# A change to a kernel

A Trainium2 kernel in raw Bass. Each change is traced through the code before it is run; then its result is given, and at the end why.

## The inputs

From the reference program:

~~~python
kernel_name = 'mk_conv_seq_d2_conv_nhwc512_r4_3c9ce2'
~~~

The reference program's inputs, by name, type and shape:

~~~text
x: float32 [4, 32, 32, 128]
L0_conv_attn_mask: float32 [16, 64, 64]
L0_conv_norm1_g: float32 [128]
L0_conv_norm1_b: float32 [128]
L0_conv_qkv_w: float32 [384, 128]
L0_conv_qkv_b: float32 [384]
L0_conv_proj_w: float32 [128, 128]
L0_conv_proj_b: float32 [128]
L0_conv_norm2_g: float32 [128]
L0_conv_norm2_b: float32 [128]
L0_conv_fc1_w: float32 [1024, 128]
L0_conv_fc1_b: float32 [1024]
L0_conv_fc2_w: float32 [128, 512]
L0_conv_fc2_b: float32 [128]
L1_conv_Wq: float32 [128, 16]
L1_conv_bq: float32 [16]
L1_conv_Wk: float32 [128, 16]
L1_conv_bk: float32 [16]
L1_conv_Wv: float32 [128, 128]
L1_conv_bv: float32 [128]
L1_conv_gamma: float32 [1]
~~~

## The kernel

This version passes the check below. Parts that the changes do not touch are left out, as marked.

~~~python
from contextlib import ExitStack
import concourse.bass as bass
import numpy as np
from concourse import mybir
F32 = mybir.dt.float32
F16 = mybir.dt.float16
BF16 = mybir.dt.bfloat16
ALU = mybir.AluOpType
ACT = mybir.ActivationFunctionType
AX = mybir.AxisListType
B, H, W, DIM = 4, 32, 32, 128
WIN, SHIFT = 8, 4
HEADS, HD = 16, 8
NWIN = (H // WIN) * (W // WIN)
WTOK = WIN * WIN
PAIRS = NWIN * B // 2
TOK = B * H * W
CHUNK = 512
CHUNKS = TOK // CHUNK
TPC = CHUNK // 128
HIDDEN = 4 * DIM
HBLK = HIDDEN // 128
# ... lines 23 to 26 left out
WSCALE = 64.0
MSCALE = 256.0
RSCALE = 1024.0
ROWS = 32
HP = HEADS // 2
MAXROW = 3 * HD
def at(start, size):
    return bass.ds(start, size)
def build(nc, t):
    ctx = ExitStack()
    with ctx:
        def sb(name, shape, dt=F32):
            return ctx.enter_context(nc.sbuf_tensor(name, shape, dt))
        def sem(name):
            return ctx.enter_context(nc.semaphore(name))
        qkv_w = sb("qkv_w", [128, 3 * DIM])
        qkv_b = sb("qkv_b", [33, 3 * DIM])
        g1b1 = sb("g1b1", [128, 4])
        gains = sb("gains", [128, 4])
        w_scaled = sb("w_scaled", [128, 2 * HIDDEN])
        b_sum = sb("b_sum", [33, 3 * DIM])
        qkv_w16 = sb("qkv_w16", [128, 2, 3 * DIM], F16)
        qkv_b16 = sb("qkv_b16", [33, 3 * DIM], F16)
        sel33 = sb("sel33", [33, 128], F16)
        rope = sb("rope", [128, 2, 2, HD])
        ident = sb("ident", [128, 128])
        ident16 = sb("ident16", [128, 128], F16)
        identb = sb("identb", [128, 128], BF16)
        proj_w = sb("proj_w", [128, DIM])
        proj_ws = sb("proj_ws", [128, DIM])
        proj_w16 = sb("proj_w16", [128, 2, DIM], F16)
        proj_b = sb("proj_b", [128, DIM])
        fc1_w = sb("fc1_w", [128, 2 * HIDDEN])
        fc1_w16 = sb("fc1_w16", [128, 2, 2 * HIDDEN], F16)
        fc1_b = sb("fc1_b", [128, 2 * HBLK])
        fc1_bias = sb("fc1_bias", [128, 2 * HBLK])
        fc2_w = sb("fc2_w", [128, HBLK, DIM])
        fc2_ws = sb("fc2_ws", [128, HBLK, DIM])
        cols = sb("cols", [128, 4])
        fg_w = sb("fg_w", [128, 2, 64])
        fg_b = sb("fg_b", [64, 4])
        wv = sb("wv", [128, DIM])
        ln_const = sb("ln_const", [128, 3, TPC])
        ones = sb("ones", [128, 128])
        mask_f = sb("mask_f", [128, 2, NWIN, WTOK])
        mask16 = sb("mask16", [128, 3, 2, NWIN, WTOK], BF16)
        mask_max = sb("mask_max", [128, 1])
        mask_any = sb("mask_any", [128, 1])
        x_all = sb("x_all", [128, PAIRS, DIM])
        a_all = sb("a_all", [128, PAIRS, 2, HP, HD])
        until_mlp = ExitStack()
        xn_all = until_mlp.enter_context(nc.sbuf_tensor("xn_all", [128, PAIRS, 2, 128], F16))
        v_hi = until_mlp.enter_context(nc.sbuf_tensor("v_hi", [128, 2, HP, 2, 2, HD + 1], F16))
        v_lo = until_mlp.enter_context(nc.sbuf_tensor("v_lo", [128, 2, HP, 2, 2, HD + 1], F16))
        q_rows = until_mlp.enter_context(nc.sbuf_tensor("q_rows", [128, 2, HEADS, ROWS], F16))
        k_rows = until_mlp.enter_context(nc.sbuf_tensor("k_rows", [128, 2, HEADS, ROWS], F16))
        k_t = until_mlp.enter_context(nc.sbuf_tensor("k_t", [128, 2, 4, 4, 128], F16))
        ps = ctx.enter_context(nc.psum_tensor("ps", [128, 8, 512], F32))
        const_loaded = sem("const_loaded")
        qkv_loaded = sem("qkv_loaded")
        mask_loaded = sem("mask_loaded")
        attn_loaded = sem("attn_loaded")
        rest_loaded = sem("rest_loaded")
        x_loaded = [sem(f"x_loaded{c}") for c in range(CHUNKS)]
        rows_set = sem("rows_set")
        v_set = sem("v_set")
        gains_ready = sem("gains_ready")
        qkv_w_scaled = sem("qkv_w_scaled")
        qkv_w_hi = sem("qkv_w_hi")
        qkv_w_lo = sem("qkv_w_lo")
        qkv_b_sum = sem("qkv_b_sum")
        qkv_b_ready = sem("qkv_b_ready")
        proj_w_scaled = sem("proj_w_scaled")
        proj_w_hi = sem("proj_w_hi")
        proj_w_lo = sem("proj_w_lo")
        mask_hi = sem("mask_hi")
        mask_rest = sem("mask_rest")
        mask_mid = sem("mask_mid")
        mask_lo = sem("mask_lo")
        mask_top = sem("mask_top")
        mask_known = sem("mask_known")
# ... lines 108 to 113 left out
        ln_stats = sem("ln_stats")
        ln_pool = sem("ln_pool")
        ln_rstd = sem("ln_rstd")
        ln_norm = sem("ln_norm")
        ln_hi = sem("ln_hi")
        ln_lo = sem("ln_lo")
        ln_turned = sem("ln_turned")
        ln_ready = sem("ln_ready")
# ... lines 122 to 142 left out
        plo_done = sem("plo_done")
# ... lines 144 to 146 left out
        def wait(eng, s, value):
            if not isinstance(value, int) or value > 0:
                eng.wait_ge(s, value)
# ... lines 150 to 331 stand in the diff
            q_t = tmp("q_t", [128, 2, 4, 128], F16)
            q_t2 = tmp("q_t2", [128, 2, 4, 128], F16)
            mx = tmp("mx", [128, 2, HEADS])
            e_buf = tmp("e_buf", [128, 2, HEADS, WTOK])
            p_hi = tmp("p_hi", [128, 2, HEADS, WTOK], F16)
            p_lo = tmp("p_lo", [128, 2, HEADS, WTOK], F16)
            rec = tmp("rec", [128, 2, HP, 2])
            S_BANK, ST_BANK, QKV_BANK, T1_BANK, T2_BANK, PV_BANK = 0, 2, 4, 5, 6, 7
            qkv_ps = ps[:, QKV_BANK, :]
            v_ps = ps[:, T2_BANK, 256:256 + DIM]
            t1_ps = ps[:, T1_BANK, :].bitcast(F16).rearrange("p (a c q) -> p a c q", a=2, c=4)
            t2_ps = ps[:, T2_BANK, 0:256].bitcast(F16).rearrange("p (c q) -> p c q", c=4)
# ... lines 344 to 352 stand in the diff
                for n in range(LOOP_TO, LAST + 1):
                    body(n, n // 2, n % 2)
            def valid(n, lag):
                return not isinstance(n, int) or 0 <= n - lag < PAIRS
            def turned_keys(copy, u, groups):
                for j in groups:
# ... lines 359 to 368 stand in the diff
                    pe.wait_ge(mask_hi, 1)
                    pe.wait_ge(mask_known, 1)
                    pe.wait_ge(v_set, 4)
                    pe.wait_ge(rows_set, 4)
                    def project(out, i, cols):
                        for n, (xs, ws) in enumerate(((0, 0), (0, 1), (1, 0))):
                            pe.matmul(out, xn_all[:, at(i, 1), xs, :].rearrange("p a q -> p (a q)"),
# ... lines 376 to 390 left out
                    def turn(out, rows):
                        for c in range(4):
                            last = pe.transpose(out[:, c, :], rows[:, 4 * c:4 * c + 4, :].rearrange("p h r -> p (h r)"),
                                                ident16[:])
                        return last
                    def body(n, it, u, parts):
                        v = 1 - u
                        def queries(buf, par):
                            return lambda h, e: buf[:, par, h // 4, 64 * e:64 * e + 64]
                        def keys(par):
# ... lines 401 to 406 stand in the diff
                            wait(pe, ka_ready, n + 1)
                            wait(pe, max_done, n)
                            scores(S_BANK, queries(q_t, u), keys(u), it, 0, parts).then_inc(s_done, 1)
                        if valid(n, 1):
                            wait(pe, q2_ready, n)
                            wait(pe, exp_done, n - 1)
                            scores(ST_BANK, keys(v), queries(q_t2, v), it if u else it - 1, 1, parts).then_inc(st_done, 1)
                        if valid(n, -1):
# ... lines 415 to 418 left out
                            turn(t1_ps[:, 1], k_rows[:, v]).then_inc(t1_done, 1)
                        if isinstance(n, int) and n == PAIRS + 1:
                            pe.wait_ge(rest_loaded, 16 * len(REST))
                            for k in range(2 * HBLK):
                                last = pe.matmul(qkv_ps[:, k:k + 1], fc1_w[:, 128 * k:128 * k + 128], g1b1[:, 3:4],
                                                 start=True, stop=True)
                            last.then_inc(fc1_b_sum, 1)
                        if valid(n, 3):
                            wait(pe, plo_done, n - 2)
                            wait(pe, norm_done, n - 3)
                            for hp in range(HP):
                                out = pv_ps[:, hp].rearrange("p e r d -> p (e r d)")
                                for k, (p, w) in enumerate(((p_hi, v_hi), (p_hi, v_lo), (p_lo, v_hi))):
                                    last = pe.matmul(out, p[:, v, 2 * hp:2 * hp + 2, :].rearrange("p h q -> p (h q)"),
                                                     w[:, v, hp].rearrange("p e r d -> p (e r d)"),
                                                     start=(k == 0 and hp == 0), stop=(k == 2), skip_group_check=True)
                            last.then_inc(pv_done, 1)
                        if valid(n, 1):
                            wait(pe, vlo_done, n - 1)
                            wait(pe, q2_ready, n)
                            project(v_ps, n - 1, slice(2 * DIM, 3 * DIM)).then_inc(v_done, 1)
                        if valid(n, 0):
                            wait(pe, mlo_done, n + 1)
                            wait(pe, q2_ready, n)
                            turn(t2_ps, q_rows[:, u]).then_inc(t2_done, 1)
# ... lines 444 to 454 stand in the diff
                        if valid(n, -2):
                            dve.wait_ge(qk_done, n + 3)
                            wait(dve, r_done, n + 1)
                            x = qkv_ps[:, 0:2 * DIM].rearrange("p (a h d) -> p a h d", a=2, h=HEADS)
                            for dst, k in ((ta, 0), (tb, 1)):
                                last = dve.tensor_tensor(dst[:, u], x,
                                                         rope[:, k].unsqueeze(2).broadcast_to([128, 2, HEADS, HD]), ALU.mult)
                            last.then_inc(rope_done, 1)
                        if valid(n, 0):
                            dve.wait_ge(s_done, n + 1)
                            dve.tensor_reduce(mx[:, u, :], ps[:, S_BANK:S_BANK + 2, :].rearrange("p b (h k) -> p (b h) k", h=8),
                                              AX.X, ALU.max).then_inc(max_done, 1)
# ... lines 467 to 469 left out
                            dve.tensor_scalar(hi, mx[:, u, :], -1.0 / MSCALE, None, ALU.mult).then_inc(mhi_done, 1)
                            dve.wait_ge(mhi_done, n + 1)
                            dve.scalar_tensor_tensor(out=lo, in0=mx[:, u, :], scalar=-1.0 / MSCALE, in1=hi,
                                                     op0=ALU.mult, op1=ALU.subtract).then_inc(mlo_done, 1)
                        if valid(n, 2):
                            dve.wait_ge(vhi_done, n - 1)
                            for e in range(2):
                                rows = slice(64 * e, 64 * e + 64)
# ... lines 478 to 485 left out
                        if valid(n, 3):
                            i = n - 3
                            dve.wait_ge(pv_done, n - 2)
                            for r in range(2):
                                rows = slice(64 * r, 64 * r + 64)
# ... lines 491 to 493 left out
                            for r in range(2):
                                rows = slice(64 * r, 64 * r + 64)
                                last = dve.tensor_tensor(
                                    a_all[rows, at(i, 1)].rearrange("p a e h d -> p h (a e) d"),
# ... lines 498 to 510 stand in the diff
                            act.wait_ge(st_done, n)
                            wait(act, plo_done, n - 2)
                            act.activation(e_buf[:, v], ps[:, ST_BANK:ST_BANK + 2, :].rearrange("p b (h q) -> p (b h) q", h=8),
                                           ACT.Exp).then_inc(exp_done, 1)
                        if valid(n, -1):
                            act.wait_ge(qt_ready, n + 2)
                            turned_keys(copy, v, (2, 3)).then_inc(ka_ready, 1)
                        if valid(n, 0):
                            act.wait_ge(t2_done, n + 1)
                            copy(q_t2[:, u], t2_ps).then_inc(q2_ready, 1)
                        if valid(n, 1):
                            act.wait_ge(v_done, n)
                            wait(act, pv_done, n - 2)
                            for e in range(2):
                                rows = slice(64 * e, 64 * e + 64)
# ... lines 526 to 528 left out
                        if valid(n, -2):
                            act.wait_ge(r_done, n + 3)
                            copy(q_rows[:, u, :, 0:16].rearrange("p h (r d) -> p h r d", r=2),
                                 rot[:, u, 0].unsqueeze(2).broadcast_to([128, HEADS, 2, HD]))
                            copy(k_rows[:, u].rearrange("p h (r d) -> p h r d", d=HD)[:, :, 0:3:2, :],
                                 rot[:, u, 1].unsqueeze(2).broadcast_to([128, HEADS, 2, HD])).then_inc(hi_done, 1)
                        if valid(n, 1):
# ... lines 536 to 544 stand in the diff
                        if valid(n, -1):
                            pool.wait_ge(hi_done, n + 2)
                            pool.tensor_tensor(q_rows[:, v, :, 16:24], rot[:, v, 0], q_rows[:, v, :, 0:8], ALU.subtract)
                            pool.memset(q_rows[:, v, :, MAXROW:MAXROW + 2], 0.0)
                            pool.tensor_tensor(k_rows[:, v, :, 8:16], rot[:, v, 1], k_rows[:, v, :, 0:8], ALU.subtract)\
                                .then_inc(lo_done, 1)
                        if valid(n, -2):
                            pool.wait_ge(rope_done, n + 3)
                            wait(pool, hi_done, n + 1)
                            pool.tensor_tensor(
                                rot[:, u].rearrange("p a h (s d) -> p (a h) s d", s=2),
                                ta[:, u].rearrange("p a h (s d) -> p (a h) s d", s=2),
                                tb[:, u].rearrange("p a h (s d) -> p (a h) s d", s=2)[:, :, ::-1, :], ALU.add)\
                                .then_inc(r_done, 1)
# ... lines 559 to 565 stand in the diff
        a_lo = sem("a_lo")
        a_turned = sem("a_turned")
# ... lines 568 to 586 left out
        with ExitStack() as st:
            def tmp(name, shape, dt=F32):
                return st.enter_context(nc.sbuf_tensor(name, shape, dt))
# ... lines 590 to 594 left out
            stats = tmp("stats2", [128, 2, TPC, 6])
            mv = tmp("mv2", [128, 2, TPC, 2])
            veps = tmp("veps2", [128, 2, TPC])
            rstd = tmp("rstd2", [128, 2, TPC])
            nmean = tmp("nmean2", [128, 2, TPC])
            nmr = tmp("nmr2", [128, 2, TPC])
# ... lines 601 to 609 left out
            def steps(eng, body, weights=lambda: None):
                body(-1, 1)
                weights()
                for c in range(0, 2):
                    body(c, c % 2)
                with eng.Fori(1, CHUNKS // 2 - 1) as it:
                    for u in range(2):
                        body(it * 2 + u, u)
                for c in range(CHUNKS - 2, CHUNKS + 2):
                    body(c, c % 2)
            def valid(c, lag):
                return not isinstance(c, int) or 0 <= c - lag < CHUNKS
            with nc.Block() as block:
                @block.gpsimd
                def _(pool):
                    pool.wait_ge(norm_done, PAIRS)
                    def body(c, u):
                        v = 1 - u
                        if valid(c, 0):
                            pool.wait_ge(l2_stats, c * 2 + 2)
                            wait(pool, l2_norm, c - 1)
                            pool.tensor_tensor(veps[:, u, :], mv[:, u, :, 1], ln_const[:, 1, :], ALU.add).then_inc(l2_pool, 1)
                            pool.tensor_tensor(nmean[:, u, :], mv[:, u, :, 0], ln_const[:, 2, :], ALU.mult).then_inc(l2_pool, 1)
                            pool.wait_ge(l2_pool, c * 3 + 2)
                            pool.tensor_tensor(rstd[:, u, :], veps[:, u, :], ln_const[:, 0, :], ALU.pow).then_inc(l2_pool, 1)
                            pool.wait_ge(l2_pool, c * 3 + 3)
                            pool.tensor_tensor(nmr[:, u, :], nmean[:, u, :], rstd[:, u, :], ALU.mult).then_inc(l2_rstd, 1)
                        if valid(c, -1):
                            pool.wait_ge(a_hi, c + 2)
                            wait(pool, a_turned, c)
                            pool.tensor_tensor(al[:, v].rearrange("p t d -> p (t d)"),
                                               a_all[:, at(c * TPC + TPC, TPC)].rearrange("p t e h d -> p (t e h d)"),
                                               ah[:, v].rearrange("p t d -> p (t d)"), ALU.subtract).then_inc(a_lo, 1)
                        if valid(c, 0):
                            pool.wait_ge(l2_hi, c + 1)
                            wait(pool, l2_turned, c - 1)
                            pool.tensor_tensor(yl[:, u, :], yn[:, u, :], yh[:, u, :], ALU.subtract).then_inc(l2_lo, 1)
                        if valid(c, -1):
                            wait(pool, x1_ready, c)
                            pool.tensor_tensor(xb[:, v], x_all[:, at(c * TPC + TPC, TPC)],
                                               proj_b[:].unsqueeze(1).broadcast_to([128, TPC, DIM]), ALU.add).then_inc(xb_ready, 1)
                    def weights():
                        pool.wait_ge(fc1_w_hi, 1)
                        pool.tensor_tensor(fc1_w16[:, 1, :], w_scaled[:], fc1_w16[:, 0, :], ALU.subtract).then_inc(fc1_w_lo, 1)
                    steps(pool, body, weights)
                @block.tensor
                def _(pe):
                    pe.wait_ge(norm_done, PAIRS)
                    pe.wait_ge(proj_w_lo, 1)
# ... lines 659 to 724 left out
                def _(dve):
                    def hidden(b, k):
# ... lines 727 to 729 left out
                        dve.scalar_tensor_tensor(out=hid[:, k % 2, :], in0=ps[:, UP_BANK[k % 2], :],
                                                 scalar=fc1_bias[:, k:k + 1], in1=sg[:, k % 2, :], op0=ALU.add,
                                                 op1=ALU.mult).then_inc(h_done, 1)
                    def body(c, u):
                        v = 1 - u
                        if valid(c, 0):
# ... lines 736 to 738 left out
                            dve.scalar_tensor_tensor(out=x1[:, u].rearrange("p t q -> p (t q)"), in0=ps[:, PRJ_BANK, :],
                                                     scalar=1.0 / WSCALE, in1=xb[:, u].rearrange("p t q -> p (t q)"),
                                                     op0=ALU.mult, op1=ALU.add).then_inc(x1_ready, 1)
# ... lines 742 to 783 left out
                def _(act):
                    act.wait_ge(norm_done, PAIRS)
                    def gate(b, k):
                        act.wait_ge(gate_done, b * HBLK + k + 1)
                        wait(act, h_done, b * HBLK + k - 1)
                        act.activation(sg[:, k % 2, :], ps[:, GATE_BANK[k % 2], :], ACT.Silu,
                                       bias=fc1_bias[:, HBLK + k:HBLK + k + 1], scale=1.0 / WSCALE).then_inc(silu_done, 1)
                    def body(c, u):
                        v = 1 - u
                        if valid(c, 2):
                            act.wait_ge(mlp_done, c - 1)
                            act.activation(x2_all[:, :, at(c * 2 - 4, 2), :],
                                           ps[:, OUT_BANK, :].rearrange("p (w b q) -> p b w q", w=2, b=B),
                                           ACT.Identity, bias=cols[:, 0:1], scale=1.0).then_inc(x2_done, 1)
                        if valid(c, 1):
                            gate(c - 1, 0)
                            gate(c - 1, 1)
                        if valid(c, -1):
                            wait(act, a_turned, c)
                            wait(act, a_lo, c)
                            act.activation(ah[:, v].rearrange("p t d -> p (t d)"),
                                           a_all[:, at(c * TPC + TPC, TPC)].rearrange("p t e h d -> p (t e h d)"), ACT.Copy)\
                                .then_inc(a_hi, 1)
                        if valid(c, 1):
                            gate(c - 1, 2)
                        if valid(c, 0):
                            act.wait_ge(l2_norm, c + 1)
                            wait(act, l2_turned, c - 1)
                            act.activation(yh[:, u, :], yn[:, u, :], ACT.Copy).then_inc(l2_hi, 1)
                        if valid(c, 1):
                            gate(c - 1, 3)
                    def weights():
                        act.activation(w_scaled[:], fc1_w[:], ACT.Identity, bias=0.0, scale=gains[:, 2:3])\
                            .then_inc(fc1_w_scaled, 1)
                        act.wait_ge(fc1_w_scaled, 1)
                        act.wait_ge(fc1_b_ready, 2)
                        act.activation(fc1_w16[:, 0, :], w_scaled[:], ACT.Copy).then_inc(fc1_w_hi, 1)
                        act.activation(fc2_ws[:].rearrange("p k d -> p (k d)"), fc2_w[:].rearrange("p k d -> p (k d)"), ACT.Copy,
                                       scale=1.0 / WSCALE).then_inc(fc2_w_ready, 1)
                    steps(act, body, weights)
# ... lines 824 to 850 left out
            def tmp(name, shape, dt=F32):
                return st.enter_context(nc.sbuf_tensor(name, shape, dt))
# ... lines 853 to 876 left out
            def steps(eng, body):
                body(-1, -1, 1, False, True)
                with eng.Fori(0, (B - 2) // 2) as it:
                    for u in range(2):
                        body(it * 2 + u, it, u, True, True)
                body(B - 2, B // 2 - 1, 0, True, True)
                body(B - 1, B // 2 - 1, 1, True, False)
            with nc.Block() as block:
                @block.gpsimd
                def _(pool):
                    for k, (rows, value) in enumerate(((f_rows[64:128], 0.0), (g_rows[64:128], 0.0), (mh[:], 0.0),
                                                       (g_rows[64:65], MSCALE), (g_rows[96:97], 1.0))):
                        wait(pool, pads_set, k)
                        pool.memset(rows, value).then_inc(pads_set, 1)
                    def fixed_place(b, u):
                        pool.tensor_copy(xs[:, u], x2_all[:, at(b, 1)].rearrange("p a w q -> p (a w q)")).then_inc(xs_ready, 1)
                    def body(b, half, u, cur, nxt):
                        if not cur:
                            pool.wait_ge(pads_set, 5)
                            pool.wait_ge(x2_done, CHUNKS)
                            for k in range(2):
                                fixed_place(k, k)
                            return
                        if not isinstance(b, int) or b + 2 < B:
                            pool.wait_ge(xg_done, b + 1)
                            fixed_place(b + 2, u)
                    steps(pool, body)
# ... lines 904 to 1064 left out
                def _(sp):
                    for u in range(2):
                        sp.sem_inc(stored[u], 32)
                    def body(b, half, u, cur, nxt):
                        if cur:
                            for k in range(2):
                                sp.wait_ge(o_ready, b * 2 + k + 1)
                                sp.dma_start(t["out"][at(b, 1), :, 512 * k:512 * k + 512].rearrange("a p n -> (a p) n"),
                                             ob[:, u, 512 * k:512 * k + 512]).then_inc(stored[u], 16)
                    steps(sp, body)
                    for u in range(2):
                        sp.wait_ge(stored[u], 32 * (B // 2 + 1))
# ... lines 1077 to 1081 left out
    rows = np.broadcast_to(ang[:, None, :], (WIN, WIN, d1)).reshape(WTOK, d1)
    cols = np.broadcast_to(ang[None, :, :], (WIN, WIN, d1)).reshape(WTOK, d1)
# ... lines 1084 to 1088 left out
    both = np.stack([table * HD ** -0.5, table], 2)
    both = np.concatenate([both, both], 1)
# ... lines 1091 to 1104 left out
    qkv_w, qkv_b = L0("qkv_w"), L0("qkv_b")
    proj = L0("proj_w")[:, ch].T
    mask = L0("attn_mask")
    both = np.stack([mask.transpose(1, 0, 2), mask.transpose(2, 0, 1)], 1)
    fc1_b = L0("fc1_b").reshape(2 * HBLK, 128).T
# ... lines 1110 to 1131 left out
        "fg_w": np.stack([np.tile(L1("Wq"), (1, 4)), np.tile(L1("Wk"), (1, 4))], 1),
        "fg_b": np.stack([np.tile(L1("bq"), 4), np.tile(L1("bk"), 4), lo_f, lo_g], 1),
# ... lines 1134 to 1148 left out
~~~

## The check

Each version is built for the chip and then run in the instruction-level simulator with its race detector on. The run must end, and the outputs must be finite and agree with the reference within bounds. A version can fail by a data race, a semaphore race, a deadlock, NaN or inf, wrong values, a read of memory that it has not written, or a refusal by the build. The simulator fills memory that was never written with NaN and refuses most reads of bytes that still belong to an earlier tile.

## Change 1, to the kernel above

~~~diff
--- before.py
+++ after.py
@@ -150,182 +150,17 @@
         with ExitStack() as st:
             def tmp(name, shape, dt=F32):
                 return st.enter_context(nc.sbuf_tensor(name, shape, dt))
-            stats = tmp("stats", [128, 2, TPC, 6])
-            mv = tmp("mv", [128, 2, TPC, 2])
-            veps = tmp("veps", [128, 2, TPC])
-            rstd = tmp("rstd", [128, 2, TPC])
-            nmean = tmp("nmean", [128, 2, TPC])
-            nmr = tmp("nmr", [128, 2, TPC])
+            stats = tmp("stats", [128, CHUNKS, TPC, 6])
+            mv = tmp("mv", [128, CHUNKS, TPC, 2])
+            veps = tmp("veps", [128, CHUNKS, TPC])
+            rstd = tmp("rstd", [128, CHUNKS, TPC])
+            nmean = tmp("nmean", [128, CHUNKS, TPC])
+            nmr = tmp("nmr", [128, CHUNKS, TPC])
             warm = tmp("warm", [128, 1])
             xn = tmp("xn", [128, 2, CHUNK])
             xh = tmp("xh", [128, 2, CHUNK], F16)
             xl = tmp("xl", [128, 2, CHUNK], F16)
             mrest = tmp("mrest", [128, 2, NWIN, WTOK])
-            ATTN = ((sel33, "sel33"), (rope, "rope"), (identb, "identb"), (proj_w, "proj_w"))
-            REST = ((fc1_w, "fc1_w"), (fc1_b, "fc1_b"), (fc2_w, "fc2_w"), (ident, "ident"), (proj_b, "proj_b"),
-                    (cols, "cols"), (fg_w, "fg_w"), (fg_b, "fg_b"), (wv, "wv"), (ones, "ones"))
-            with nc.Block() as block:
-                @block.sync
-                def _(sp):
-                    for c in range(CHUNKS):
-                        sp.dma_start(x_all[:, TPC * c:TPC * c + TPC, :],
-                                     t["x"][:, TPC * c:TPC * c + TPC, :]).then_inc(x_loaded[c], 16)
-                    for dst, name in REST:
-                        sp.dma_start(dst[:], t[name]).then_inc(rest_loaded, 16)
-                @block.scalar
-                def _(act):
-                    for dst, name in ((ln_const, "ln_const"), (ident16, "ident16")):
-                        act.dma_start(dst[:], t[name]).then_inc(const_loaded, 16)
-                    for dst, name in ((g1b1, "g1b1"), (qkv_w, "qkv_w"), (qkv_b, "qkv_b")):
-                        act.dma_start(dst[:], t[name]).then_inc(qkv_loaded, 16)
-                    act.dma_start(mask_f[:], t["mask"]).then_inc(mask_loaded, 16)
-                    for dst, name in ATTN:
-                        act.dma_start(dst[:], t[name]).then_inc(attn_loaded, 16)
-                    def copy(out, in_):
-                        return act.activation(out, in_, ACT.Copy)
-                    act.wait_ge(v_set, 4)
-                    act.activation(warm[:], v_hi[:, 0, 0, 0, 0, 0:1], ACT.Exp)
-                    for c in range(CHUNKS + 1):
-                        if c < CHUNKS:
-                            act.wait_ge(ln_norm, c + 1)
-                            if c >= 2:
-                                act.wait_ge(ln_turned, c - 1)
-                                act.wait_ge(ln_lo, c - 1)
-                            copy(xh[:, c % 2, :], xn[:, c % 2, :]).then_inc(ln_hi, 1)
-                        if c >= 1:
-                            act.wait_ge(ln_turned, c)
-                            copy(xn_all[:, TPC * c - TPC:TPC * c].rearrange("p t s q -> p (t s q)"),
-                                 ps[:, (c - 1) % 2, :].bitcast(F16)).then_inc(ln_ready, 1)
-                        if c == 0:
-                            act.wait_ge(gains_ready, 1)
-                            act.activation(w_scaled[:, 0:3 * DIM], qkv_w[:], ACT.Identity, bias=0.0, scale=gains[:, 0:1])\
-                                .then_inc(qkv_w_scaled, 1)
-                            act.wait_ge(qkv_w_scaled, 1)
-                            copy(qkv_w16[:, 0, :], w_scaled[:, 0:3 * DIM]).then_inc(qkv_w_hi, 1)
-                        if c == 2:
-                            act.wait_ge(mask_loaded, 16)
-                            copy(mask16[:, 0], mask_f[:]).then_inc(mask_hi, 1)
-                        if c == 4:
-                            act.wait_ge(mask_rest, 1)
-                            copy(mask16[:, 1], mrest[:]).then_inc(mask_mid, 1)
-                        if c == 5:
-                            act.wait_ge(attn_loaded, 16 * len(ATTN))
-                            act.activation(proj_ws[:], proj_w[:], ACT.Copy, scale=WSCALE).then_inc(proj_w_scaled, 1)
-                            act.wait_ge(proj_w_scaled, 1)
-                            copy(proj_w16[:, 0, :], proj_ws[:]).then_inc(proj_w_hi, 1)
-                @block.vector
-                def _(dve):
-                    for rows in (k_t, q_rows, k_rows):
-                        dve.memset(rows[:].bitcast(F32), 0.0).then_inc(rows_set, 1)
-                    dve.wait_ge(rows_set, 3)
-                    dve.memset(k_rows[:, :, :, MAXROW:MAXROW + 2], MSCALE).then_inc(rows_set, 1)
-                    def norm(c):
-                        dve.wait_ge(ln_rstd, c + 1)
-                        if c >= 2:
-                            dve.wait_ge(ln_lo, c - 1)
-                            dve.wait_ge(ln_hi, c - 1)
-                        for k in range(TPC):
-                            last = dve.tensor_scalar(xn[:, c % 2, 128 * k:128 * k + 128], x_all[:, TPC * c + k, :],
-                                                     rstd[:, c % 2, k:k + 1], nmr[:, c % 2, k:k + 1], ALU.mult, ALU.add)
-                        last.then_inc(ln_norm, 1)
-                    for c in range(CHUNKS + 1):
-                        if c < CHUNKS:
-                            dve.wait_ge(x_loaded[c], 16)
-                            if c >= 2:
-                                dve.wait_ge(ln_rstd, c - 1)
-                            for k in range(TPC):
-                                last = dve.bn_stats(stats[:, c % 2, k, :], x_all[:, TPC * c + k, :])
-                            last.then_inc(ln_stats, 1)
-                            dve.wait_ge(ln_stats, 2 * c + 1)
-                            for k in range(TPC):
-                                last = dve.bn_aggr(mv[:, c % 2, k, :], stats[:, c % 2, k, :])
-                            last.then_inc(ln_stats, 1)
-                        if c == 1:
-                            dve.wait_ge(qkv_loaded, 48)
-                            dve.tensor_scalar(gains[:], g1b1[:], WSCALE, None, ALU.mult).then_inc(gains_ready, 1)
-                        if c >= 1:
-                            norm(c - 1)
-                        if c == 3:
-                            dve.wait_ge(qkv_b_sum, 1)
-                            dve.tensor_tensor(b_sum[:], ps[0:33, 2, 0:3 * DIM], qkv_b[:], ALU.add).then_inc(qkv_b_ready, 1)
-                            dve.wait_ge(qkv_b_ready, 1)
-                            dve.tensor_scalar(qkv_b16[:], b_sum[:], WSCALE, None, ALU.mult).then_inc(qkv_b_ready, 1)
-                            dve.wait_ge(qkv_b_ready, 2)
-                            dve.scalar_tensor_tensor(out=qkv_b16[32:33, :], in0=b_sum[32:33, :], scalar=WSCALE,
-                                                     in1=qkv_b16[32:33, :], op0=ALU.mult, op1=ALU.subtract)\
-                                .then_inc(qkv_b_ready, 1)
-                        if c == 4:
-                            dve.wait_ge(mask_hi, 1)
-                            dve.tensor_tensor(mrest[:], mask_f[:], mask16[:, 0], ALU.subtract).then_inc(mask_rest, 1)
-                        if c == 7:
-                            dve.wait_ge(mask_mid, 1)
-                            dve.tensor_reduce(mask_max[:], mask16[:, 1, 0].rearrange("p w k -> p (w k)"), AX.X, ALU.max,
-                                              apply_absolute_value=True).then_inc(mask_top, 1)
-                @block.gpsimd
-                def _(pool):
-                    for k, (part, value) in enumerate(((v_hi[:], 0.0), (v_lo[:], 0.0),
-                                                       (v_hi[0:64, :, :, 0, :, HD:HD + 1], WSCALE),
-                                                       (v_hi[64:128, :, :, 1, :, HD:HD + 1], WSCALE))):
-                        if k >= 1:
-                            pool.wait_ge(v_set, k)
-                        pool.memset(part, value).then_inc(v_set, 1)
-                    pool.wait_ge(v_set, 4)
-                    pool.wait_ge(const_loaded, 32)
-                    for c in range(CHUNKS + 1):
-                        if c < CHUNKS:
-                            pool.wait_ge(ln_stats, 2 * c + 2)
-                            if c >= 2:
-                                pool.wait_ge(ln_norm, c - 1)
-                            pool.tensor_tensor(veps[:, c % 2, :], mv[:, c % 2, :, 1], ln_const[:, 1, :], ALU.add)\
-                                .then_inc(ln_pool, 1)
-                            pool.tensor_tensor(nmean[:, c % 2, :], mv[:, c % 2, :, 0], ln_const[:, 2, :], ALU.mult)\
-                                .then_inc(ln_pool, 1)
-                            pool.wait_ge(ln_pool, 3 * c + 2)
-                            pool.tensor_tensor(rstd[:, c % 2, :], veps[:, c % 2, :], ln_const[:, 0, :], ALU.pow)\
-                                .then_inc(ln_pool, 1)
-                            pool.wait_ge(ln_pool, 3 * c + 3)
-                            pool.tensor_tensor(nmr[:, c % 2, :], nmean[:, c % 2, :], rstd[:, c % 2, :], ALU.mult)\
-                                .then_inc(ln_rstd, 1)
-                        if c >= 1:
-                            i = c - 1
-                            pool.wait_ge(ln_hi, i + 1)
-                            if i >= 2:
-                                pool.wait_ge(ln_turned, i - 1)
-                            pool.tensor_tensor(xl[:, i % 2, :], xn[:, i % 2, :], xh[:, i % 2, :], ALU.subtract)\
-                                .then_inc(ln_lo, 1)
-                        if c == 3:
-                            pool.wait_ge(qkv_w_hi, 1)
-                            pool.tensor_tensor(qkv_w16[:, 1, :], w_scaled[:, 0:3 * DIM], qkv_w16[:, 0, :], ALU.subtract)\
-                                .then_inc(qkv_w_lo, 1)
-                    pool.wait_ge(proj_w_hi, 1)
-                    pool.tensor_tensor(proj_w16[:, 1, :], proj_ws[:], proj_w16[:, 0, :], ALU.subtract).then_inc(proj_w_lo, 1)
-                    pool.wait_ge(mask_top, 1)
-                    pool.partition_all_reduce(mask_any[:], mask_max[:], 128, bass.bass_isa.ReduceOp.max)\
-                        .then_inc(mask_known, 1)
-                    pool.wait_ge(mask_known, 1)
-                    with pool.If(pool.value_load(mask_any[0:1, 0:1].bitcast(mybir.dt.int32)) > 0):
-                        pool.tensor_tensor(mask16[:, 2].rearrange("p s w k -> p (s w k)"),
-                                           mrest[:].rearrange("p s w k -> p (s w k)"),
-                                           mask16[:, 1].rearrange("p s w k -> p (s w k)"), ALU.subtract).then_inc(mask_lo, 1)
-                @block.tensor
-                def _(pe):
-                    pe.wait_ge(const_loaded, 32)
-                    for c in range(CHUNKS):
-                        pe.wait_ge(ln_lo, c + 1)
-                        if c >= 2:
-                            pe.wait_ge(ln_ready, c - 1)
-                        out = ps[:, c % 2, :].bitcast(F16).rearrange("p (t s q) -> p t s q", s=2, t=TPC)
-                        for s, src in enumerate((xh, xl)):
-                            for k in range(TPC):
-                                last = pe.transpose(out[:, k, s, :], src[:, c % 2, 128 * k:128 * k + 128], ident16[:])
-                        last.then_inc(ln_turned, 1)
-                        if c == 0:
-                            pe.wait_ge(qkv_loaded, 48)
-                            pe.matmul(ps[0:33, 2, 0:3 * DIM], g1b1[:, 1:2].broadcast_to([128, 33]), qkv_w[:], start=True,
-                                      stop=True).then_inc(qkv_b_sum, 1)
-        with ExitStack() as st:
-            def tmp(name, shape, dt=F32):
-                return st.enter_context(nc.sbuf_tensor(name, shape, dt))
             ta = tmp("ta", [128, 2, 2, HEADS, HD])
             tb = tmp("tb", [128, 2, 2, HEADS, HD])
             rot = tmp("rot", [128, 2, 2, HEADS, HD])
@@ -344,9 +179,14 @@
             pv_ps = ps[:, PV_BANK, 0:HP * 4 * (HD + 1)].rearrange("p (h e r d) -> p h e r d", h=HP, e=2, r=2)
             FIRST, LAST = -2, PAIRS + 2
             LOOP_FROM, LOOP_TO = 4, PAIRS - 2
-            def steps(eng, body):
+            EARLY = 2
+            def steps(eng, body, norm, turn):
                 for n in range(FIRST, LOOP_FROM):
                     body(n, n // 2, n % 2)
+                    if n - FIRST + EARLY + 1 < CHUNKS:
+                        norm(n - FIRST + EARLY + 1)
+                    if n - FIRST + EARLY < CHUNKS:
+                        turn(n - FIRST + EARLY)
                 with eng.Fori(LOOP_FROM // 2, LOOP_TO // 2) as it:
                     for u in range(2):
                         body(it * 2 + u, it, u)
@@ -359,10 +199,35 @@
                     rows = slice(ROWS * j, ROWS * j + ROWS)
                     last = copy(k_t[rows, u, j], t1_ps[rows, 1])
                 return last
+            ATTN = ((sel33, "sel33"), (rope, "rope"), (identb, "identb"), (proj_w, "proj_w"))
+            REST = ((fc1_w, "fc1_w"), (fc1_b, "fc1_b"), (fc2_w, "fc2_w"), (ident, "ident"), (proj_b, "proj_b"),
+                    (cols, "cols"), (fg_w, "fg_w"), (fg_b, "fg_b"), (wv, "wv"), (ones, "ones"))
+            def nothing(c):
+                pass
             with nc.Block() as block:
+                @block.sync
+                def _(sp):
+                    for c in range(CHUNKS):
+                        sp.dma_start(x_all[:, TPC * c:TPC * c + TPC, :],
+                                     t["x"][:, TPC * c:TPC * c + TPC, :]).then_inc(x_loaded[c], 16)
+                    for dst, name in REST:
+                        sp.dma_start(dst[:], t[name]).then_inc(rest_loaded, 16)
                 @block.tensor
                 def _(pe):
-                    pe.wait_ge(ln_ready, CHUNKS)
+                    def ln_turn(c):
+                        pe.wait_ge(ln_lo, c + 1)
+                        wait(pe, ln_ready, c)
+                        out = ps[:, PV_BANK, :].bitcast(F16).rearrange("p (t s q) -> p t s q", s=2, t=TPC)
+                        for s, src in enumerate((xh, xl)):
+                            for k in range(TPC):
+                                last = pe.transpose(out[:, k, s, :], src[:, c % 2, 128 * k:128 * k + 128], ident16[:])
+                        last.then_inc(ln_turned, 1)
+                    pe.wait_ge(const_loaded, 32)
+                    ln_turn(0)
+                    pe.wait_ge(qkv_loaded, 48)
+                    pe.matmul(ps[0:33, S_BANK, 0:3 * DIM], g1b1[:, 1:2].broadcast_to([128, 33]), qkv_w[:], start=True,
+                              stop=True).then_inc(qkv_b_sum, 1)
+                    ln_turn(1)
                     pe.wait_ge(qkv_w_lo, 1)
                     pe.wait_ge(qkv_b_ready, 3)
                     pe.wait_ge(attn_loaded, 16 * len(ATTN))
@@ -401,6 +266,7 @@
                             return lambda h, e: k_t[:, par, h % 4, h // 4, 64 * e:64 * e + 64]
                         if valid(n, -2):
                             wait(pe, rope_done, n + 2)
+                            pe.wait_ge(ln_ready, (n + 2) // TPC + 1 if isinstance(n, int) and n < LOOP_FROM else CHUNKS)
                             project(qkv_ps[:, 0:2 * DIM], n + 2, slice(0, 2 * DIM)).then_inc(qk_done, 1)
                         if valid(n, 0):
                             wait(pe, kd_ready, n + 1)
@@ -444,11 +310,58 @@
                     rest = pe.value_load(mask_any[0:1, 0:1].bitcast(mybir.dt.int32))
                     with pe.If(rest > 0):
                         pe.wait_ge(mask_lo, 1)
-                        steps(pe, lambda n, it, u: body(n, it, u, 3))
+                        steps(pe, lambda n, it, u: body(n, it, u, 3), nothing, ln_turn)
                     with pe.If(rest < 1):
-                        steps(pe, lambda n, it, u: body(n, it, u, 1))
+                        steps(pe, lambda n, it, u: body(n, it, u, 1), nothing, ln_turn)
                 @block.vector
                 def _(dve):
+                    for rows in (k_t, q_rows, k_rows):
+                        dve.memset(rows[:].bitcast(F32), 0.0).then_inc(rows_set, 1)
+                    dve.wait_ge(rows_set, 3)
+                    dve.memset(k_rows[:, :, :, MAXROW:MAXROW + 2], MSCALE).then_inc(rows_set, 1)
+                    def ln_stats_of(c):
+                        dve.wait_ge(x_loaded[c], 16)
+                        for k in range(TPC):
+                            last = dve.bn_stats(stats[:, c, k, :], x_all[:, TPC * c + k, :])
+                        last.then_inc(ln_stats, 1)
+                        dve.wait_ge(ln_stats, 2 * c + 1)
+                        for k in range(TPC):
+                            last = dve.bn_aggr(mv[:, c, k, :], stats[:, c, k, :])
+                        last.then_inc(ln_stats, 1)
+                    def ln_norm_of(c):
+                        dve.wait_ge(ln_rstd, c + 1)
+                        if c >= 2:
+                            dve.wait_ge(ln_lo, c - 1)
+                            dve.wait_ge(ln_hi, c - 1)
+                        for k in range(TPC):
+                            last = dve.tensor_scalar(xn[:, c % 2, 128 * k:128 * k + 128], x_all[:, TPC * c + k, :],
+                                                     rstd[:, c, k:k + 1], nmr[:, c, k:k + 1], ALU.mult, ALU.add)
+                        last.then_inc(ln_norm, 1)
+                    ln_stats_of(0)
+                    ln_stats_of(1)
+                    dve.wait_ge(qkv_loaded, 48)
+                    dve.tensor_scalar(gains[:], g1b1[:], WSCALE, None, ALU.mult).then_inc(gains_ready, 1)
+                    ln_norm_of(0)
+                    ln_stats_of(2)
+                    ln_norm_of(1)
+                    ln_stats_of(3)
+                    dve.wait_ge(qkv_b_sum, 1)
+                    dve.tensor_tensor(b_sum[:], ps[0:33, S_BANK, 0:3 * DIM], qkv_b[:], ALU.add).then_inc(qkv_b_ready, 1)
+                    ln_norm_of(2)
+                    dve.wait_ge(qkv_b_ready, 1)
+                    dve.tensor_scalar(qkv_b16[:], b_sum[:], WSCALE, None, ALU.mult).then_inc(qkv_b_ready, 1)
+                    dve.wait_ge(qkv_b_ready, 2)
+                    dve.scalar_tensor_tensor(out=qkv_b16[32:33, :], in0=b_sum[32:33, :], scalar=WSCALE,
+                                             in1=qkv_b16[32:33, :], op0=ALU.mult, op1=ALU.subtract).then_inc(qkv_b_ready, 1)
+                    dve.wait_ge(mask_hi, 1)
+                    dve.tensor_tensor(mrest[:], mask_f[:], mask16[:, 0], ALU.subtract).then_inc(mask_rest, 1)
+                    ln_stats_of(4)
+                    ln_stats_of(5)
+                    dve.wait_ge(mask_mid, 1)
+                    dve.tensor_reduce(mask_max[:], mask16[:, 1, 0].rearrange("p w k -> p (w k)"), AX.X, ALU.max,
+                                      apply_absolute_value=True).then_inc(mask_top, 1)
+                    ln_stats_of(6)
+                    ln_stats_of(7)
                     dve.wait_ge(attn_loaded, 16 * len(ATTN))
                     def body(n, it, u):
                         v = 1 - u
@@ -498,13 +411,49 @@
                                     pv_ps[rows, :, :, r, 0:HD],
                                     rec[rows, v].unsqueeze(3).broadcast_to([64, HP, 2, HD]), ALU.mult)
                             last.then_inc(norm_done, 1)
-                    steps(dve, body)
+                    steps(dve, body, ln_norm_of, nothing)
                 @block.scalar
                 def _(act):
-                    act.wait_ge(rows_set, 4)
-                    act.wait_ge(v_set, 4)
+                    for dst, name in ((ln_const, "ln_const"), (ident16, "ident16")):
+                        act.dma_start(dst[:], t[name]).then_inc(const_loaded, 16)
+                    for dst, name in ((g1b1, "g1b1"), (qkv_w, "qkv_w"), (qkv_b, "qkv_b")):
+                        act.dma_start(dst[:], t[name]).then_inc(qkv_loaded, 16)
+                    act.dma_start(mask_f[:], t["mask"]).then_inc(mask_loaded, 16)
+                    for dst, name in ATTN:
+                        act.dma_start(dst[:], t[name]).then_inc(attn_loaded, 16)
                     def copy(out, in_):
                         return act.activation(out, in_, ACT.Copy)
+                    def ln_hi_of(c):
+                        act.wait_ge(ln_norm, c + 1)
+                        if c >= 2:
+                            act.wait_ge(ln_turned, c - 1)
+                            act.wait_ge(ln_lo, c - 1)
+                        copy(xh[:, c % 2, :], xn[:, c % 2, :]).then_inc(ln_hi, 1)
+                    def ln_turned_of(c):
+                        act.wait_ge(ln_turned, c + 1)
+                        copy(xn_all[:, TPC * c:TPC * c + TPC].rearrange("p t s q -> p (t s q)"),
+                             ps[:, PV_BANK, :].bitcast(F16)).then_inc(ln_ready, 1)
+                    act.wait_ge(v_set, 4)
+                    act.wait_ge(rows_set, 4)
+                    act.activation(warm[:], v_hi[:, 0, 0, 0, 0, 0:1], ACT.Exp)
+                    ln_hi_of(0)
+                    act.wait_ge(gains_ready, 1)
+                    act.activation(w_scaled[:, 0:3 * DIM], qkv_w[:], ACT.Identity, bias=0.0, scale=gains[:, 0:1])\
+                        .then_inc(qkv_w_scaled, 1)
+                    act.wait_ge(qkv_w_scaled, 1)
+                    copy(qkv_w16[:, 0, :], w_scaled[:, 0:3 * DIM]).then_inc(qkv_w_hi, 1)
+                    ln_hi_of(1)
+                    ln_turned_of(0)
+                    act.wait_ge(mask_loaded, 16)
+                    copy(mask16[:, 0], mask_f[:]).then_inc(mask_hi, 1)
+                    ln_turned_of(1)
+                    ln_hi_of(2)
+                    act.wait_ge(mask_rest, 1)
+                    copy(mask16[:, 1], mrest[:]).then_inc(mask_mid, 1)
+                    act.wait_ge(attn_loaded, 16 * len(ATTN))
+                    act.activation(proj_ws[:], proj_w[:], ACT.Copy, scale=WSCALE).then_inc(proj_w_scaled, 1)
+                    act.wait_ge(proj_w_scaled, 1)
+                    copy(proj_w16[:, 0, :], proj_ws[:]).then_inc(proj_w_hi, 1)
                     def body(n, it, u):
                         v = 1 - u
                         if valid(n, 1):
@@ -536,9 +485,55 @@
                             act.wait_ge(exp_done, n)
                             wait(act, pv_done, n - 2)
                             copy(p_hi[:, v], e_buf[:, v]).then_inc(phi_done, 1)
-                    steps(act, body)
+                    steps(act, body, ln_hi_of, ln_turned_of)
                 @block.gpsimd
                 def _(pool):
+                    for k, (part, value) in enumerate(((v_hi[:], 0.0), (v_lo[:], 0.0),
+                                                       (v_hi[0:64, :, :, 0, :, HD:HD + 1], WSCALE),
+                                                       (v_hi[64:128, :, :, 1, :, HD:HD + 1], WSCALE))):
+                        if k >= 1:
+                            pool.wait_ge(v_set, k)
+                        pool.memset(part, value).then_inc(v_set, 1)
+                    pool.wait_ge(v_set, 4)
+                    pool.wait_ge(const_loaded, 32)
+                    def ln_rstd_of(c):
+                        pool.wait_ge(ln_stats, 2 * c + 2)
+                        pool.tensor_tensor(veps[:, c, :], mv[:, c, :, 1], ln_const[:, 1, :], ALU.add).then_inc(ln_pool, 1)
+                        pool.tensor_tensor(nmean[:, c, :], mv[:, c, :, 0], ln_const[:, 2, :], ALU.mult).then_inc(ln_pool, 1)
+                        pool.wait_ge(ln_pool, 3 * c + 2)
+                        pool.tensor_tensor(rstd[:, c, :], veps[:, c, :], ln_const[:, 0, :], ALU.pow).then_inc(ln_pool, 1)
+                        pool.wait_ge(ln_pool, 3 * c + 3)
+                        pool.tensor_tensor(nmr[:, c, :], nmean[:, c, :], rstd[:, c, :], ALU.mult).then_inc(ln_rstd, 1)
+                    def ln_lo_of(c):
+                        pool.wait_ge(ln_hi, c + 1)
+                        if c >= 2:
+                            pool.wait_ge(ln_turned, c - 1)
+                        pool.tensor_tensor(xl[:, c % 2, :], xn[:, c % 2, :], xh[:, c % 2, :], ALU.subtract)\
+                            .then_inc(ln_lo, 1)
+                    ln_rstd_of(0)
+                    ln_rstd_of(1)
+                    ln_lo_of(0)
+                    ln_rstd_of(2)
+                    ln_lo_of(1)
+                    pool.wait_ge(qkv_w_hi, 1)
+                    pool.tensor_tensor(qkv_w16[:, 1, :], w_scaled[:, 0:3 * DIM], qkv_w16[:, 0, :], ALU.subtract)\
+                        .then_inc(qkv_w_lo, 1)
+                    ln_rstd_of(3)
+                    ln_lo_of(2)
+                    ln_rstd_of(4)
+                    ln_rstd_of(5)
+                    pool.wait_ge(mask_top, 1)
+                    pool.partition_all_reduce(mask_any[:], mask_max[:], 128, bass.bass_isa.ReduceOp.max)\
+                        .then_inc(mask_known, 1)
+                    ln_rstd_of(6)
+                    ln_rstd_of(7)
+                    pool.wait_ge(proj_w_hi, 1)
+                    pool.tensor_tensor(proj_w16[:, 1, :], proj_ws[:], proj_w16[:, 0, :], ALU.subtract).then_inc(proj_w_lo, 1)
+                    pool.wait_ge(mask_known, 1)
+                    with pool.If(pool.value_load(mask_any[0:1, 0:1].bitcast(mybir.dt.int32)) > 0):
+                        pool.tensor_tensor(mask16[:, 2].rearrange("p s w k -> p (s w k)"),
+                                           mrest[:].rearrange("p s w k -> p (s w k)"),
+                                           mask16[:, 1].rearrange("p s w k -> p (s w k)"), ALU.subtract).then_inc(mask_lo, 1)
                     pool.wait_ge(rows_set, 4)
                     def body(n, it, u):
                         v = 1 - u
@@ -559,7 +554,7 @@
                         if valid(n, 2):
                             pool.wait_ge(phi_done, n - 1)
                             pool.tensor_tensor(p_lo[:, u], e_buf[:, u], p_hi[:, u], ALU.subtract).then_inc(plo_done, 1)
-                    steps(pool, body)
+                    steps(pool, body, ln_lo_of, nothing)
         until_mlp.close()
         x2_all = sb("x2_all", [128, B, NWIN, WTOK])
         a_hi = sem("a_hi")
~~~

### Trace

1. Hunks, in order.
- Hunk 1: `stats`, `mv`, `veps`, `rstd`, `nmean`, `nmr` grow from 2 slots to `CHUNKS`. The separate layer-norm block is removed, and its temporaries now share one stack with attention's.
- Hunk 2: `steps` takes `norm` and `turn`, with `EARLY = 2`, called after each static `body(n)`.
- Hunk 3: ATTN and REST lists, the SP loads, and PE `ln_turn`, which now writes `PV_BANK` (7); `qkv_b_sum`'s matmul goes to `S_BANK` (0).
- Hunk 4: `ln_ready` is waited per pair in PE's projection.
- Hunks 5 to 7: PE `steps` calls; the DVE prologue.
- Hunk 8: the ACT prologue, with `ln_turned_of` reading `PV_BANK`.
- Hunk 9: the Pool prologue and `ln_lo_of`.

2. Sizes: TOK = 4096, CHUNKS = 8, TPC = 4, PAIRS = 32. Does everything still fit once the stacks merge? Persistent tensors come to about 82 KB, those of `until_mlp` to about 31 KB (`xn_all` 16384, `k_t` 8192, the rest 6400), the norm temporaries to about 18 KB and the attention ones to about 27 KB. The sum is near 158 KB, well below the roughly 208 KiB usable.

3. Chunk schedule. Static n runs -2..3. `norm(n+5)` gives chunks 3,4,5,6,7 for n = -2..2. `turn(n+4)` gives 2,3,4,5,6,7 for n = -2..3. The prologues do `ln_turn` 0 and 1, `ln_hi_of` 0 to 2, `ln_lo_of` 0 to 2 and `ln_norm_of` 0 to 2. Each chunk occurs once per engine, so the final counts are ln_ready = 8 and ln_turned = 8.

4. Does the prologue hang? PE `ln_turn(0)` needs ln_lo 1, fed by Pool after ACT `ln_hi_of(0)` and DVE `ln_norm_of(0)`. `ln_turn(1)` needs ln_ready 1, from ACT `ln_turned_of(0)`, which follows `ln_hi_of(1)` and needs only ln_turned 1. DVE waits for qkv_b_sum, which PE issues between the two turns. DVE's wait for mask_hi is met before ACT waits for mask_rest. ACT's mask_mid then releases mask_top, and Pool reaches mask_top after rstd 5, whose stats DVE issued earlier. Pool's `ln_lo_of(2)` needs ln_hi 3, which ACT gives before its mask_rest wait. No cycle.

5. Does the static part hang? At n = -2 PE needs ln_ready 1, then `ln_turn(2)` needs ln_lo 3 and ln_ready 2, both supplied by prologues. ACT `ln_hi_of(3)` needs ln_norm 4, from DVE `ln_norm_of(3)`, whose needs are ln_rstd 4, ln_lo 2 and ln_hi 2. At n = 3 the projection needs ln_ready 5//4+1 = 2. At n = 4 it needs 8, and ACT's `ln_turned_of(7)` comes after its body(3), which needs nothing of PE's body(4). This runs through.

6. `qkv_b_sum` in bank 0: could the first scores overwrite it before DVE reads? PE does `pe.wait_ge(qkv_b_ready, 3)` before any body, and `b_sum`'s read gives the first of those three increments. The bank is free by then. The fp32 DVE read and the PE write are legal for PSUM.

7. `xh`/`xl` reuse: `ln_hi_of(c)` waits ln_turned c-1, so the transposes of chunk c-2 are complete, and ln_lo c-1 covers Pool's read. `ln_lo_of(c)` waits ln_turned c-1. `xn` is protected by ln_lo and ln_hi. The stats buffers are one slot per chunk, which covers the removed `ln_rstd` and `ln_norm` slot waits.

8. `PV_BANK` has two users. Do their lifetimes overlap? Attention's use starts under `if valid(n, 3)`, so at n = 3 for pair 0, inside the static range. PE's order is body(2), `ln_turn(6)`, body(3) with the pair 0 PV matmuls, then `ln_turn(7)`.

9. What holds `ln_turn(7)` back? `pe.wait_ge(ln_lo, 8)` and `wait(pe, ln_ready, 7)`. ln_lo 8 comes from Pool `ln_lo_of(7)` after body(2), fed by ACT `ln_hi_of(7)` and DVE `ln_norm_of(7)`, also after their body(2). ln_ready 7 comes from ACT `ln_turned_of(6)` after body(2). None depends on DVE's body(3).

10. DVE's body(3) reads the pair 0 result late: `dve.wait_ge(pv_done, n - 2)` (1), then reciprocals and `tensor_tensor` from `pv_ps[rows, :, :, r, 0:HD]`, then `norm_done`. PE's last waits in body(3) are vlo_done 2, q2_ready 3 and mlo_done 4. DVE increments mlo_done in its `valid(n, 0)` part, before the `valid(n, 3)` part. So nothing makes PE wait for norm_done 1 before the chunk 7 transposes overwrite the bank. The first norm_done wait above zero is in body(4). This is an unordered TensorE write against a VectorE read of one bank, on all quadrants, which the Trainium skill's PSUM page treats as a collision with wrong data.

11. The other direction: do the PV matmuls of body(3) wait for ACT's read of chunk 6 from bank 7? Their waits are `plo_done` 1 and `norm_done` 0. Earlier visible ACT-fed waits in PE's body(3) are ka_ready 4, q2_ready 3 and exp_done 2, all incremented inside ACT bodies up to 2, before `ln_turned_of(6)`. The ln_ready wait is only 2. Lines 415 to 418 are left out, but the rows they consume for pair 4 come from hi_done in ACT body(2), again before that read. On the printed lines this is a second unordered pair.

12. Chunk 7's read by ACT against body(4)'s PV matmuls: body(4) waits ln_ready 8 at its head under `valid(n, -2)`, so ACT has finished. That side closes.

13. Loop reads of `xn_all` are covered by ln_ready 8; the static values 1, 1, 1, 1, 2, 2 cover pairs 0 to 5. `v_hi` and the row memsets are waited by rows_set 4 and v_set 4 on PE and ACT.

14. Forecast: the build and prologue should go through. Bank 7 is then shared by the layer-norm transposes and the PV products with no ordering at n = 3. The missing edge from DVE's pair 0 read to `ln_turn(7)` exists on every schedule, so the race detector should report it, or the matching pair with ACT's chunk 6 read. Wrong values would only follow from that.

Verdict before the run: it fails with a data race (chance of passing: 4 in 100).

### Result

The version failed with a data race.

~~~text
PsumBankConflict: PSUM bank conflict (core 0): PE WRITE(ps) and the earlier Activation READ(ps) both use PSUM bank 7, partitions 0-31, and nothing orders them: the earlier instruction is Activation instruction #61 and engine PE is only synchronized with Activation instructions through #60.
Prior Instruction I-3059 : ACT Activation wait:S[ln_turned]>=7 out=[dt.float16@xn_all_set+6144:[[8192, 128], [1, 1024]]] in=[dt.float16@ps_set+7168:[[8192, 128], [1, 1024]], 0, 1, 0] func=ActivationFunctionType.Copy  update:S[ln_ready]++1
Current Instruction I-1807 :  PE Matmult wait:S[plo_done]>=1 out=[dt.float32@ps_set+3584:[[4096, 128], [1, 36]]] in=[dt.float16@v_hi_set:[[576, 128], [1, 36]], dt.float16@p_hi_set:[[2048, 128], [1, 128]]] start_tensor_calc=True stop_tensor_calc=False tile_size=(128, 128) tile_position=(0, 0) 
~~~

## Trying a fix

Step 11 found this pair. PE matmult I-1807, with its `plo_done` 1 wait, is pair 0's first PV write; Activation #61, I-3059, waiting for `ln_turned` 7, is chunk 6's read. The repair needs `ln_ready` 7 there and, for step 10's pair, `norm_done` 1 before `ln_turn(7)`.

~~~diff
--- before.py
+++ after.py
@@ -218,4 +218,5 @@
                         pe.wait_ge(ln_lo, c + 1)
                         wait(pe, ln_ready, c)
+                        wait(pe, norm_done, c - 6)
                         out = ps[:, PV_BANK, :].bitcast(F16).rearrange("p (t s q) -> p t s q", s=2, t=TPC)
                         for s, src in enumerate((xh, xl)):
@@ -293,4 +294,6 @@
                             wait(pe, plo_done, n - 2)
                             wait(pe, norm_done, n - 3)
+                            if isinstance(n, int) and n < LOOP_FROM:
+                                pe.wait_ge(ln_ready, n - FIRST + EARLY)
                             for hp in range(HP):
                                 out = pv_ps[:, hp].rearrange("p e r d -> p (e r d)")
~~~

At n = 3 the first new wait is 3 + 2 + 2 = 7, so PV follows chunk 6's read; the second is 7 - 6 = 1, so the chunk 7 transposes follow DVE's read. Neither supplier appears to need a later PE step: ACT gives the first after body(2), DVE the second in body(3). Left-out waits could still close a cycle, or another fault could surface, but passing looks likely. Chance of passing: 85 in 100.

The patched version passed the check.

The run confirms that the two waits together order PE's writes to bank 7 and that no wait cycle arises; the patched version was not run on a chip. No run tested the first wait without the second, so the need for the second rests on step 10's argument. The patch cures the fault and keeps the interleaving. It gives up PE running ahead: PV waits for ACT's chunk 6 read, and `ln_turn(7)` with all PE work behind it waits for DVE's `norm_done`.

## Why change 1 failed

The rule is the message's and the Trainium skill's on PSUM: two engines on one bank and quadrant must be ordered. The skill measured `PSUM_COLLISION` and wrong read data, so on a chip the result would be at risk whenever the accesses overlap.

The passing kernel used banks 0 and 1 for these transposes in a block of its own, and attention's PE waited `ln_ready` for all `CHUNKS`.

The trace in hindsight. The forecast before the change was run was right. Step 11 decided it: it names exactly the reported pair. Step 1 is false in two places, and harmlessly so. It puts the calls of `norm` and `turn` after each static `body(n)`, but only the bodies before `eng.Fori` are followed by them, not those after the loop. It also miscounts the diff, which has eight hunks, not nine. Hunk 5 holds PE's `steps` calls and the DVE prologue, hunk 6 the ACT prologue, hunk 7 the Pool prologue and hunk 8 Pool's `steps` call. Step 14 led with step 10's pair and gave the reported one as the alternative, although PE meets the PV matmuls before `ln_turn(7)`. Step 11 noted left-out lines among its evidence; the message's "only synchronized with Activation instructions through #60" settles that they order nothing later. Step 10's fault, DVE's pair 0 read against `ln_turn(7)`, was not reported. No printed wait orders that pair, but lines 376 to 390, which hold the rest of `project`, are left out, so the argument assumes that they add no such wait. The patched version closes it with `wait(pe, norm_done, c - 6)`.

To carry over. When a prologue's work is interleaved with a pipeline and borrows one of its PSUM banks, list each engine's accesses to that bank in order around the first pipeline use. Where the two share a quadrant, require that use to be ordered after the borrower's latest read, and any borrower's write after it to be ordered after the pipeline's last read before that write.
